# A change to a kernel

A Trainium2 kernel in Tile. Each change is traced through the code before it is run; then its result is given, and at the end why.

## The inputs

From the reference program:

~~~python
kernel_name = 'mk_prb_d2_jaxref_r8_37a456'
~~~

The reference program's inputs, by name, type and shape:

~~~text
L0_attn_x: float32 [32, 256, 128]
L0_attn_Wq: float32 [128, 128]
L0_attn_Wk: float32 [128, 128]
L0_attn_Wv: float32 [128, 128]
L0_attn_Wo: float32 [128, 128]
L0_ffn_gate_w: float32 [12, 128]
L0_ffn_expert_bias: float32 [12]
L0_ffn_w1: float32 [8, 256, 128]
L0_ffn_w2: float32 [8, 128, 256]
L1_attn_Wq: float32 [4, 128, 128]
L1_attn_Wk: float32 [4, 128, 128]
L1_attn_Wv: float32 [4, 128, 128]
L1_attn_Wg: float32 [4, 128, 128]
L1_attn_Wo: float32 [4, 128, 128]
L1_attn_W1: float32 [4, 128, 256]
L1_attn_W2: float32 [4, 256, 128]
L1_attn_ln_scale: float32 [128]
L1_attn_ln_bias: float32 [128]
L1_attn_gn_scale: float32 [4, 128]
L1_attn_gn_bias: float32 [4, 128]
L1_ffn_gate_w: float32 [8, 128]
L1_ffn_w_up: float32 [8, 384, 128]
L1_ffn_w_down: float32 [8, 128, 192]
L1_ffn_sg_gate: float32 [192, 128]
L1_ffn_sg_up: float32 [192, 128]
L1_ffn_sg_down: float32 [128, 192]
~~~

## The kernel

This version passes the check below. Parts that the changes do not touch are left out, as marked.

~~~python
from contextlib import ExitStack
import numpy as np
import concourse.bass as bass
import concourse.bass_types as bass_types
import concourse.tile as tile
from concourse import mybir
from concourse._compat import with_exitstack
from concourse.masks import make_identity
F32 = mybir.dt.float32
U32 = mybir.dt.uint32
BF16 = mybir.dt.bfloat16
AF = mybir.ActivationFunctionType
# ... lines 13 to 15 left out
P = 128
TB = 4
NTOK = TB * P
EPS = 1e-5
NEG = -1e30
H0, D0 = 16, 8
E0, EF0 = 12, 8
L1, H1, D1 = 4, 8, 16
E1, HALF = 8, 192
C_ACTIVE = 7
LATE = 4
RANKS = (10, 11, 12, 13)
LAST, BEHIND = 6, 20
HC = HALF // 2
NT = 39
class Step:
    def __init__(self, *args, **kwargs):
# ... lines 33 to 48 stand in the diff
R_ROUTE = 7
R_BACK = 6
R_FRONT = 6
# ... lines 52 to 57 stand in the diff
    def start_of(self, s):
        if any(a.end is None for a in s.after):
            return None
        start = max([self.busy.get(s.engine, 0.0), s.at] + [a.end for a in s.after])
        for tag in set(s.take):
            n = s.take.count(tag)
# ... lines 64 to 69 stand in the diff
            for run in runs:
                run, r = run if isinstance(run, tuple) else (run, [rank])
                self.heads.append([run, next(run), r])
        while self.heads and not until():
            starts = [self.start_of(h[1]) for h in self.heads]
            first = min(s for s in starts if s is not None)
            n = min(
                (n for n, s in enumerate(starts) if s is not None and s <= first + NEARLY),
                key=lambda n: (self.heads[n][2][0], n),
            )
# ... lines 80 to 85 stand in the diff
            s.end = start + s.time + s.lag
            for tag in s.drop:
                self.free[tag].append(s.end)
            self.heads[n][1] = next(run, None)
            if self.heads[n][1] is None:
                self.heads.pop(n)
@with_exitstack
def tile_two_layers(ctx: ExitStack, tc: tile.TileContext, t: dict, out: bass.AP):
    nc = tc.nc
    x = t["x"]
    NB = x.shape[0] // NTOK
    xv = x.rearrange("(b t p) d -> b p t d", t=TB, p=P)
    ov = out.rearrange("(b t p) d -> b p t d", t=TB, p=P)
    perm = ctx.enter_context(tc.tile_pool(name="perm", bufs=1))
# ... lines 100 to 103 left out
    NJ = NB * TB
# ... lines 105 to 117 left out
    def rstd_by_steps(small, ve, n, bufs=None):
        r, y, a, c = (
            small.tile([P, n], F32, tag=f"{tag}{n}", name=tag, bufs=bufs) for tag in ("rstd", "rs_y", "rs_a", "rs_c")
# ... lines 121 to 124 left out
        nc.vector.tensor_tensor(a, y, y, ALU.mult)
        nc.vector.tensor_tensor(a, a, ve, ALU.mult)
        nc.vector.scalar_tensor_tensor(c, a, -10.0 / 3.0, a, ALU.add, ALU.mult)
        nc.vector.scalar_tensor_tensor(c, c, 5.0, y, ALU.add, ALU.mult)
        nc.vector.tensor_tensor(a, c, c, ALU.mult)
        nc.vector.scalar_tensor_tensor(a, a, -0.5 * 0.375**3, ve, ALU.mult, ALU.mult)
# ... lines 131 to 137 stand in the diff
        def big(name):
            return small.tile(shape, F32, tag=f"{name}{E}", name=name)
        def one(name):
            return small.tile([P, TB], F32, tag=f"{name}_1", name=name)
# ... lines 142 to 152 left out
        lg2 = big("lg2")
        nc.vector.scalar_tensor_tensor(lg2, oh1, NEG, lg, ALU.mult, ALU.add)
        m2, _ = first_max(lg2, 1)
        d, ex = one("d"), one("ex")
        nc.vector.tensor_tensor(d, m2, m1, ALU.subtract)
# ... lines 158 to 164 stand in the diff
        nc.vector.tensor_tensor(w[:, :, 1], ex, w[:, :, 0], ALU.mult)
        return a
    def slots(tag, oh, ntile, deps):
        E = EF0
        used = ("w",) * 3 + ("a",) * 3
        a = Step("DVE", 0.7, deps, take=used)
# ... lines 171 to 181 left out
        before, total = (sums[:, i, :].rearrange("p (j e) -> p j e", e=E) for i in range(2))
        nc.tensor.matmul(sums[:, 0, :], lhsT=sortc["below"], rhs=m_, start=True, stop=True)
        nc.tensor.matmul(sums[:, 1, :], lhsT=sortc["ones"], rhs=m_, start=True, stop=True)
        def running(a, n, bufs, after, time):
            k, i = 1, 0
            while k < n:
                after = Step("DVE", time, [after])
# ... lines 189 to 228 left out
            done, sortc["tiles"], ends.unsqueeze(1).to_broadcast([P, ntile, E]), ALU.is_ge
# ... lines 230 to 241 left out
    def const(name, eng=None, pool=perm):
        src = t[name]
        dst = pool.tile(list(src.shape), F32, tag=name, name=name)
        (eng or nc.sync).dma_start(dst, src)
        return dst
    with ExitStack() as ph:
        ph.enter_context(tc.manual_schedule())
        wk = ph.enter_context(tc.tile_pool(name="work", bufs=2))
        small = ph.enter_context(tc.tile_pool(name="small", bufs=7))
        few = ph.enter_context(tc.tile_pool(name="few", bufs=2))
        both = {
            "xr": 4, "xh": 3, "xT": 4, "w": 3, "xg": 4, "sg": 2, "a": 3, "yg": 2, "yk": 4,
            "route": 3, "tile": 6,
        }
        first = {"qa": 2, "ka": 2, "q2": 2, "av": 2, "big": 10, "ot": 2, "on": 2, "oo": 2, "back": 3, "ready": 3}
        second = {
            "chain": C_ACTIVE, "X": C_ACTIVE, "va": 3, "big": 5, "qh": 3, "kh": 2, "xl": 2, "rk": 2, "kt": 2, "gT": 3, "st": 3,
            "yT": 2, "yt": 2, "yn": 2, "z": 2, "fin": 2,
        }
        home = {tag: wk for tag in both}
# ... lines 262 to 267 left out
        def buf(tag, *shape):
            if tag in psums:
                return psums[tag].tile([P, *shape], F32, tag=tag, name=f"p_{tag}")
            return home[tag].tile([P, *shape], F32, tag=tag, name=tag, bufs=count[tag])
        w = Weave()
        att = ExitStack()
        share(att, s=3, mm=2)
# ... lines 275 to 287 stand in the diff
        identb = apool.tile([P, P], BF16, tag="identb", name="identb")
        nc.vector.tensor_copy(identb, ident)
        mask = apool.tile([P, 2, P], BF16, tag="mask", name="mask")
        nc.vector.tensor_copy(mask, cbf)
        avs = []
        for i in range(2):
            va = apool.tile([P, TB, H0, 32], F32, tag=f"va{i}", name="va")
# ... lines 295 to 303 stand in the diff
        vecs = const("vecs", nc.scalar)
        gate1 = const("gate1", nc.scalar)
        desc1 = const("desc1", nc.scalar)
        ln_s, ln_b = vecs[:, 0:1], vecs[:, 1:2]
        shared = perm.tile([P, 4 * HC + 2 * P], F32, tag="shared", name="shared")
# ... lines 309 to 312 left out
        def statistics(x, dep):
# ... lines 314 to 316 left out
            mv = small.tile([P, TB, 2], F32, tag="mv", name="mv")
# ... lines 318 to 321 left out
            ve = small.tile([P, TB], F32, tag="ve", name="ve")
# ... lines 323 to 338 stand in the diff
            w = buf("w", 4 * HC + 2 * P)
# ... lines 340 to 346 stand in the diff
            a = Step("PE", 0.45, [x_], take=("mm", "xT"), drop=("xg",))
# ... lines 348 to 364 stand in the diff
            a = Step("PE", 1.72, deps, take=("s", "big"))
# ... lines 366 to 369 left out
            a = Step("ACT", 0.93, [a], drop=("s",), table="silu")
# ... lines 371 to 386 left out
        def gated(w, x, deps):
            hidden = []
            for c in range(2):
                a = Step("PE", 1.72, deps, take=("s", "sg", "a"))
                yield a
                ps = buf("s", 2, NTOK)
# ... lines 393 to 403 stand in the diff
                hidden.append(h)
# ... lines 405 to 417 left out
        def second_expert(n):
            w, xgT, deps = yield from gathered(n, lambda: rows_of[1], "ud", 4 * HC + 2 * P)
# ... lines 420 to 424 left out
        def add_experts(x, b, source, wt, dep, tail):
            g = []
            for i in range(TB):
                for k in range(2):
                    s = Step("POOL", 1.27, tail, take=("yk",) if k == 0 else (), lag=2.6)
                    yield s
                    if k == 0:
                        yk = buf("yk", 2, P)
                    nc.gpsimd.indirect_dma_start(
                        yk[:, k, :], None, ys, bass.IndirectOffsetOnAxis(ap=source()[:, b * TB + i, k : k + 1], axis=0)
# ... lines 435 to 441 stand in the diff
                        x[:, i, :], yk[:, k, :], wt[:, b * TB + i, k : k + 1], x[:, i, :], ALU.mult, ALU.add
# ... lines 443 to 470 stand in the diff
                nc.tensor.matmul(pl[:, i, :], lhsT=xnT[:, i * P : (i + 1) * P], rhs=gate0, start=True, stop=True)
            o = few.tile([P, TB, 2, E0], F32, tag="o", name="o")
            w = few.tile([P, TB, 2], F32, tag="wo", name="wo")
            def logits():
                lg = few.tile([P, TB, E0], F32, tag="lg0", name="lg0")
# ... lines 476 to 482 stand in the diff
            nc.vector.tensor_reduce(w0[:, js, :], o[:, :, :, 0:EF0], AX.X, ALU.add)
            nc.vector.tensor_tensor(w0[:, js, :], w0[:, js, :], w, ALU.mult)
            nc.vector.tensor_tensor(w, w, w0[:, js, :], ALU.subtract)
            wz = few.tile([P, TB], F32, tag="wz", name="wz")
            nc.vector.tensor_reduce(wz, w, AX.X, ALU.add)
            for i in range(TB):
# ... lines 489 to 495 stand in the diff
            yield a
# ... lines 497 to 507 stand in the diff
                for i in range(TB):
                    j = b * TB + i
                    for k in range(2):
                        s = Step() if k == 0 else marks[j]
                        yield s.be("POOL", 1.27, [l], drop=("xg",) if (i, k) == (TB - 1, 1) else (), lag=2.6)
# ... lines 513 to 547 left out
        def masked(banks, which):
            for n in range(4):
                for i in range(4):
# ... lines 551 to 554 left out
                    dst = banks[n][part, :, cols]
                    nc.tensor.matmul(
                        dst,
                        lhsT=identb[rows, rows],
                        rhs=m.unsqueeze(1).to_broadcast(list(dst.shape)),
                        start=False,
                        stop=True,
                        skip_group_check=True,
# ... lines 563 to 569 stand in the diff
            deps = []
            for c in range(2):
                a = Step("PE", 0.88, [l], take=("mm", "qa") if c == 0 else ("mm",))
                yield a
                if c == 0:
                    qa = buf("qa", 2, NTOK)
# ... lines 576 to 581 left out
            for c in range(2):
# ... lines 583 to 599 left out
                deps.append(a)
            a = Step("PE", 0.93, [l], take=("mm", "av"), drop=("xT",))
            yield a
            va, mw = avs.pop(0)
            pv = buf("mm", TB, P)
            for i in range(TB):
# ... lines 606 to 612 stand in the diff
                pv.rearrange("p t (g u d) -> p (t g) u d", u=2, d=D0),
            )
            mv = mw.rearrange("p t c (g u r) -> p t g c u r", u=2, r=16)
            q2 = None
            def carry(s):
# ... lines 618 to 623 left out
                for c in range(2):
                    for i in range(2):
                        nc.tensor.transpose(pm[:, c, i, :], mw[:, 2 * s + i, c, :], ident)
                yield carried[b][s].be("DVE", 0.62, [a], drop=("mm",) if s == 0 else ("mm", "qa"))
                q_ = slice(2 * s * P, 2 * s * P + 2 * P)
                nc.vector.tensor_tensor(
                    q2[:, :, q_], pm.rearrange("p c i n -> p c (i n)"), qa[:, :, q_], ALU.add
                )
# ... lines 632 to 638 stand in the diff
                    for gp in range(2):
# ... lines 640 to 650 left out
                for gp in range(2):
                    tops.append(Step("DVE", 1.2, [a], drop=("s",)))
                    yield tops[-1]
                    for c in range(2):
                        nc.vector.tensor_reduce(
                            mv[:, 2 * s, 2 * gp : 2 * gp + 2, c, :, 9],
                            ps[gp][:, :, 2 * c : 2 * c + 2, :],
                            AX.X,
                            ALU.max,
# ... lines 660 to 666 stand in the diff
                        for gg in range(2):
                            r = rows32(gp, gg)
                            nc.tensor.matmul(
                                ps[gp][:, gg, :, :],
                                lhsT=qa[r, c, k0 + P : k0 + 2 * P],
# ... lines 672 to 677 left out
                    for gp in range(2):
                        tops.append(Step("DVE", 1.14, [a], drop=("s",)))
                        yield tops[-1]
                        nc.vector.tensor_reduce(
                            mv[:, 2 * s + 1, 2 * gp : 2 * gp + 2, c, :, 9], ps[gp], AX.X, ALU.max, negate=True
                        )
                yield from carry(s)
                st[b] = (q2, ka, va, mw, v_)
# ... lines 686 to 692 stand in the diff
                    for gp in range(2):
                        for gg in range(2):
                            r = rows32(gp, gg)
                            if c is None:
# ... lines 697 to 721 left out
                es, deps = [], []
                for gp in range(2):
                    deps.append(Step("ACT", 0.95, [a], drop=("s",), table="exp"))
                    yield deps[-1]
                    e = buf("big", 2, 4, P)
                    nc.scalar.activation(e, ps[gp], AF.Exp)
                    es.append(e)
                return es, deps
# ... lines 730 to 736 stand in the diff
                    po = buf("mm", 2, 2 * P)
                for u in range(2):
                    for kb in range(2):
                        for j in range(4):
                            gp, gg = divmod(j, 2)
                            nc.tensor.matmul(
# ... lines 743 to 746 left out
                                else e0[0][gp][:, gg, 2 * u : 2 * u + 2, :].rearrange("p q n -> p (q n)"),
# ... lines 748 to 750 left out
                                tile_position=(0, 32 * j),
# ... lines 752 to 758 stand in the diff
                a = Step("PE", 0.45, [a], take=("mm", "on"), drop=("ot",))
# ... lines 760 to 777 left out
            def project(s, on, dep):
                a = Step("PE", 0.25, [on[1]], take=("mm", "oo"), drop=("on",))
                yield a
# ... lines 781 to 791 stand in the diff
                    nc.tensor.matmul(py[:, qt, :], lhsT=oo[:, qt, :], rhs=l0w[:, 5, :], start=True, stop=True)
                a = Step("DVE", 0.34, [a, dep], drop=("mm",))
                yield a
                dst = x[:, 2 * s : 2 * s + 2, :]
                nc.vector.tensor_tensor(dst, py, dst, ALU.add)
                return a
            po = None
            first_take = ("back",)
            yield Step("SP", 0.0, [carried[b][0]])
            q2, ka, va, mw, v_ = st[b]
            e1 = yield from scores(0)
            first_take = ()
            e0 = yield from scores(0, 0)
            yield from weigh(0, 0, e0, e1, ("big", "big"))
            e0 = yield from scores(0, 1)
            a = yield from weigh(0, 1, e0, e1, ("big",) * 4)
# ... lines 808 to 814 stand in the diff
            yield from project(0, on, l)
            yield from weigh(1, 0, f0, f1, ("big", "big", "back"))
            f0 = yield from scores(1, 1)
            a = yield from weigh(1, 1, f0, f1, ("big",) * 4 + ("ka", "q2", "av", "ready"))
# ... lines 819 to 848 stand in the diff
                nc.tensor.matmul(pl[:, i, :], lhsT=xnT[:, i * P : (i + 1) * P], rhs=gate1, start=True, stop=True)
# ... lines 850 to 855 left out
            routed[b].end = s.end
            hidden, a = yield from gated(shared, xnT, [a])
# ... lines 858 to 875 stand in the diff
            a = Step("ACT", 0.68, [a], drop=("mm",))
            yield a
            xl = buf("xl", NTOK)
            nc.scalar.activation(xl, ps, AF.Identity, scale=ln_s, bias=ln_b)
            return xl, a
        def retention(l, X, dep):
            xl, x_ = yield from normed(X, dep)
            k_ = []
            for s in range(2):
                a = Step("PE", 0.89, [x_], take=("mm", "rk", "kt") if s == 0 else ("mm", "rk"))
                yield a
                if s == 0:
                    kt = buf("kt", TB, 2, P)
                pk = buf("mm", NTOK)
                for i in range(2):
                    tok = slice((2 * s + i) * P, (2 * s + i + 1) * P)
                    nc.tensor.matmul(
                        pk[:, 2 * i * P : 2 * (i + 1) * P],
                        lhsT=xl[:, tok],
                        rhs=wr[:, l, 0:2, :].rearrange("p w n -> p (w n)"),
                        start=True,
                        stop=True,
# ... lines 898 to 904 stand in the diff
                        r[:, w, :].rearrange("p (n w) -> p n w", w=2),
                        pairs if w == 0 else pairs[:, :, ::-1],
                        turns[:, w, :].rearrange("p (n w) -> p n w", w=2),
                        ALU.mult,
# ... lines 909 to 915 left out
            a = Step("PE", 0.89, [x_], take=("mm", "va"))
# ... lines 917 to 919 left out
            for i in range(TB):
# ... lines 921 to 927 stand in the diff
                pv.rearrange("p t (g u d) -> p t g u d", u=2, d=D1),
            )
            for w in range(2):
                a = Step("PE", 0.45, k_, take=("mm", "qh" if w == 0 else "kh"))
                yield a
                pt = buf("mm", NTOK)
# ... lines 934 to 945 stand in the diff
                yield kh_[1]
                nc.vector.tensor_scalar(kh[:, 1, :], pt, masks[:, 5:6], None, ALU.mult)
            a = Step("PE", 0.87, [x_], take=("mm", "gT"), drop=("xl",))
# ... lines 949 to 955 stand in the diff
            a = Step("PE", 0.46, k_ + [v_], take=("mm", "st"))
            yield a
            pst = buf("mm", 2, P)
            vh = va.rearrange("p t (g u) (v d) -> p t g (u v) d", u=2, d=D1)[:, :, :, ::3, :]
            for s in range(2):
# ... lines 961 to 972 stand in the diff
# ... lines 973 to 1006 left out
# ... lines 1007 to 1013 stand in the diff
# ... lines 1014 to 1023 left out
                for i in range(TB):
                    for g in range(4):
                        nc.tensor.matmul(
# ... lines 1027 to 1031 left out
                            skip_group_check=True,
# ... lines 1033 to 1039 stand in the diff
            a = Step("PE", 0.45, [a], take=("mm", "yt"), drop=("yT",))
# ... lines 1041 to 1065 stand in the diff
            yn = buf("yn", TB, P)
            nc.gpsimd.tensor_tensor(
                yn.rearrange("p t (h d) -> p (t h) d", d=D1), yv, r.unsqueeze(2).to_broadcast([P, NG, D1]), ALU.mult
            )
            a = Step("PE", 0.45, [a], take=("mm", "z"), drop=("yn",))
# ... lines 1071 to 1081 left out
            nc.gpsimd.tensor_tensor(z, z, gT, ALU.mult)
            a = Step("PE", 0.89, [a], take=("mm",), drop=("z",))
            yield a
            po = buf("mm", TB, P)
            for i in range(TB):
# ... lines 1087 to 1093 stand in the diff
        def feed_forward(l, X, dep):
            xl, a = yield from normed(X, dep)
            a = Step("PE", 1.72, [a], take=("s", "big"), drop=("xl",))
# ... lines 1097 to 1107 left out
            for i in range(TB):
                for f in range(2):
                    nc.tensor.matmul(
                        py[:, i, :],
                        lhsT=hs[:, f, i * P : (i + 1) * P],
                        rhs=w2r[:, l, f, :],
# ... lines 1114 to 1125 stand in the diff
            for l in range(L1):
# ... lines 1127 to 1148 stand in the diff
        )
        carried = [[Step(), Step()] for _ in range(NB)]
        cleared, done0, done1 = ([Step() for _ in range(NT)] for _ in range(3))
        ready = {"w12": Step(), "ud": Step()}
        scattered = {name: [Step() for _ in range(NJ)] for name in ready}
        rows_of, slot_of, st = [], [], {}
# ... lines 1155 to 1169 stand in the diff
        att.close()
        share(ph, s=2, mm=4)
        cpool = ph.enter_context(tc.tile_pool(name="retention", bufs=1, side="right"))
# ... lines 1173 to 1192 stand in the diff
            nc.gpsimd.memset(va, 0.0)
            vas.append(va)
        ranks = [[RANKS[0]] for _ in range(NB)]
        w.go(
# ... lines 1197 to 1210 left out
def _constants():
# ... lines 1212 to 1214 left out
    after = np.where(p[None, :] > row, NEG, 0.0).astype(f)
# ... lines 1216 to 1222 left out
    kc = np.zeros((P, 2, 2, S), f)
# ... lines 1224 to 1235 left out
    turns = np.stack([np.stack([w * decay[:, :, None], g * w / decay[:, :, None]], 1) for w, g in (
        (np.repeat(cos[:, None], H1, 1), 1.0), (np.repeat(sin[:, None], H1, 1), -1.0))], 1)
    turns = turns.reshape(2, P, 2, 2 * P).transpose(1, 2, 0, 3).reshape(P, 2, NTOK)
    hm = (p[:, None] // D1) == (p[None, :] // D1)
    cm = (p[:, None] == p[None, :]) - ((p[:, None] // D1) == (p[None, :] // D1)) / D1
# ... lines 1241 to 1251 left out
        "tiles": np.broadcast_to(np.arange(NT, dtype=f)[:, None], (P, NT, EF0)),
# ... lines 1253 to 1312 left out
~~~

## The check

Each version is built for the chip and then run in the instruction-level simulator with its race detector on. The run must end, and the outputs must be finite and agree with the reference within bounds. A version can fail by a data race, a semaphore race, a deadlock, NaN or inf, wrong values, a read of memory that it has not written, or a refusal by the build. The simulator fills memory that was never written with NaN and refuses most reads of bytes that still belong to an earlier tile. Tile gives a tile its slot at its first write; tiles of one tag take their slots in the order in which the code first writes them, while other ready work may be reordered; a deadlock over slots is found when the kernel is built.

## Change 1, to the kernel above

~~~diff
--- before.py
+++ after.py
@@ -33,16 +33,18 @@
         self.end = None
         if args:
             self.be(*args, **kwargs)
-    def be(self, engine, time, after=(), take=(), drop=(), lag=None, table=None, at=0.0):
+    def be(self, engine, time, after=(), take=(), drop=(), lag=None, table=None, at=0.0, tiled=(False, False)):
         self.engine, self.time, self.after, self.take, self.drop, self.table = engine, time, after, take, drop, table
         self.lag = LAGS[engine] if lag is None else lag
-        self.at = at
+        self.at, self.tiled = at, tiled
         return self
 LAGS = {"PE": 0.25, "DVE": 0.15, "ACT": 0.18, "POOL": 0.12, "SP": 0.2}
 TABLE_LOAD = 1.3
+TILING = 0.095
 NEARLY = 0.05
 PACE = 10.0
 SCATTER = (2, 20)
+CLEAR = 4.0
 FINISH, SECOND = 50, 25
 R_PREP = 7
 R_FIRST = 4
@@ -52,6 +54,7 @@
 class Weave:
     def __init__(self):
         self.free, self.busy, self.table, self.heads, self.held = {}, {}, None, [], ()
+        self.tiled = False
     def give(self, buffers, at=0.0):
         for tag, n in buffers.items():
             self.free[tag] = [at] * n
@@ -64,6 +67,8 @@
             if tag in self.held or len(self.free[tag]) < n:
                 return None
             start = max(start, sorted(self.free[tag])[n - 1])
+        if s.engine == "PE" and s.tiled[0] and not self.tiled:
+            start += TILING
         return start + TABLE_LOAD if s.table not in (None, self.table) else start
     def go(self, *groups, until=lambda: False):
         for rank, runs in groups:
@@ -80,6 +85,8 @@
             run, s, _ = self.heads[n]
             start = starts[n]
             self.table = s.table or self.table
+            if s.engine == "PE":
+                self.tiled = s.tiled[1]
             for tag in s.take:
                 self.free[tag].remove(min(self.free[tag]))
             self.busy[s.engine] = start + s.time
@@ -131,7 +138,7 @@
         nc.vector.scalar_tensor_tensor(r, a, 1.5 * 0.375, c, ALU.add, ALU.mult)
         return r
     def top2(small, logits, desc, E, oh, w, dep):
-        a = Step("DVE", 2.1, [dep], drop=("mm",))
+        a = Step("DVE", 2.75, [dep], drop=("mm",))
         yield a
         lg = logits()
         shape = [P, TB, E]
@@ -158,7 +165,7 @@
         a = Step("ACT", 0.15, [a], table="exp")
         yield a
         nc.scalar.activation(ex, d, AF.Exp)
-        a = Step("DVE", 0.4, [a])
+        a = Step("DVE", 0.5, [a])
         yield a
         nc.vector.tensor_scalar(d, ex, 1.0, None, ALU.add)
         nc.vector.reciprocal(w[:, :, 0], d)
@@ -275,13 +282,16 @@
         apool = att.enter_context(tc.tile_pool(name="attention", bufs=1, side="right"))
         home.update({tag: apool for tag in first})
         count.update(first)
+        fro = ExitStack()
+        fpool = fro.enter_context(tc.tile_pool(name="front", bufs=1))
+        home["qa"] = fpool
         gate0 = const("gate0")
         ebias = const("ebias", nc.scalar)
         desc0 = const("desc0", nc.scalar)
         masks = const("masks", nc.scalar)
         l0w = const("l0w", pool=apool)
         qb = const("qb", nc.scalar, apool)
-        kc = const("kc", nc.scalar, apool)
+        kc = const("kc", nc.scalar, fpool)
         cbf = buf("big", 2, P)
         nc.scalar.dma_start(cbf, t["causal"])
         sortc = {n: const(n, nc.scalar) for n in ("below", "ones", "steps", "tiles", "part")}
@@ -295,9 +305,10 @@
             nc.gpsimd.memset(va, 0.0)
             for u in range(2):
                 nc.gpsimd.memset(va[:, :, u::2, 16 * u + D0 : 16 * u + D0 + 1], 1.0)
-            mw = apool.tile([P, TB, 2, P], F32, tag=f"mw{i}", name="mw")
+            mw = fpool.tile([P, TB, 2, P], F32, tag=f"mw{i}", name="mw")
             nc.gpsimd.memset(mw, 0.0)
             avs.append((va, mw))
+        wv = perm.tile([P, L1, P], F32, tag="wv", name="wv")
         oh = perm.tile([P, NJ, 2, EF0], F32, tag="oh", name="oh")
         w0 = perm.tile([P, NJ, 2], F32, tag="w0", name="w0")
         wt1 = perm.tile([P, NJ, 2], F32, tag="wt1", name="wt1")
@@ -323,16 +334,25 @@
             nc.vector.tensor_scalar(ve, mv[:, :, 1], EPS, None, ALU.add)
             m = small.tile([P, TB], F32, tag="m", name="m")
             nc.vector.tensor_scalar(m, mv[:, :, 0], -1.0, None, ALU.mult)
-            a = Step("POOL", 1.2, [a])
+            a = Step("POOL", 1.3, [a])
             yield a
             r = rstd(small, ve, TB)
             nc.gpsimd.tensor_tensor(m, m, r, ALU.mult)
             return m, r, a
-        def scaled(dst, x, m, r):
-            for i in range(TB):
+        def scaled(tag, x, m, r, dep):
+            a = [Step("ACT", 0.8, [dep], take=(tag,)), Step("DVE", 0.52, [dep])]
+            yield a[0]
+            dst = buf(tag, TB, P)
+            for i in range(2):
                 nc.scalar.activation(
                     dst[:, i, :], x[:, i, :], AF.Identity, scale=r[:, i : i + 1], bias=m[:, i : i + 1]
                 )
+            yield a[1]
+            for i in range(2, TB):
+                nc.vector.tensor_scalar(
+                    dst[:, i, :], x[:, i, :], r[:, i : i + 1], m[:, i : i + 1], ALU.mult, ALU.add
+                )
+            return dst, a
         def gathered(n, rows, table, width):
             w_ = Step("POOL", 1.0, [ready[table]], take=("tile", "w"), lag=4.0)
             yield w_
@@ -340,7 +360,7 @@
             nc.gpsimd.indirect_dma_start(
                 w[:, :width], None, t[table], bass.IndirectOffsetOnAxis(ap=rows()[:, n : n + 1], axis=0)
             )
-            x_ = Step("SP", 0.1, scattered[table], take=("xg",), lag=4.0)
+            x_ = Step("SP", 0.45, scattered[table], take=("xg",), lag=4.0)
             yield x_
             xg = buf("xg", TB, P)
             nc.sync.dma_start(xg, xs[n * NTOK : (n + 1) * NTOK, :].rearrange("(p i) d -> p i d", p=P))
@@ -348,17 +368,17 @@
             yield a
             ps = buf("mm", NTOK)
             turn(ps, xg)
-            a = Step("ACT", 0.53, [a], drop=("mm",))
+            a = Step("ACT", 0.57, [a], drop=("mm",))
             yield a
             xgT = buf("xT", NTOK)
             nc.scalar.copy(xgT, ps)
             return w, xgT, [w_, a]
         def stored(n, py, a, mark):
-            a = Step("DVE", 0.62, [a], drop=("mm",))
+            a = Step("DVE", 0.66, [a], drop=("mm",))
             yield a
             yg = buf("yg", TB, P)
             nc.vector.tensor_copy(yg, py)
-            yield mark.be("SP", 0.1, [a], drop=("yg", "tile"), lag=2.6)
+            yield mark.be("SP", 0.45, [a], drop=("yg", "tile"), lag=2.6)
             nc.sync.dma_start(ys[n * NTOK : (n + 1) * NTOK, :].rearrange("(p i) d -> p i d", p=P), yg)
         def first_expert(n):
             w, xgT, deps = yield from gathered(n, lambda: rows_of[0], "w12", 4 * P)
@@ -393,11 +413,11 @@
                 for f in range(2):
                     lo = (2 * f + c) * HC
                     nc.tensor.matmul(ps[:HC, f, :], lhsT=w[:, lo : lo + HC], rhs=x, start=True, stop=True)
-                a = Step("ACT", 0.5, [a], table="silu")
+                a = Step("ACT", 0.57, [a], table="silu")
                 yield a
                 sg = buf("sg", NTOK)
                 nc.scalar.activation(sg[:HC], ps[:HC, 0, :], AF.Silu)
-                a = Step("DVE", 0.62, [a], drop=("s", "sg"))
+                a = Step("DVE", 0.66, [a], drop=("s", "sg"))
                 yield a
                 h = buf("a", NTOK)
                 nc.vector.tensor_tensor(h[:HC], sg[:HC], ps[:HC, 1, :], ALU.mult)
@@ -435,7 +455,7 @@
                     )
                 g.append((s, yk))
             for i, (s, yk) in enumerate(g):
-                a = Step("DVE", 0.8, [s, dep], drop=("yk",))
+                a = Step("DVE", 0.7, [s, dep], drop=("yk",))
                 yield a
                 for k in range(2):
                     nc.vector.scalar_tensor_tensor(
@@ -443,28 +463,25 @@
                     )
             return a
         def prepare(b):
-            l = Step("SP", 0.1, take=("xr",), lag=3.5, at=PACE * b)
+            l = Step("SP", 0.45, take=("xr",), lag=3.5, at=PACE * b)
             yield l
             x = buf("xr", TB, P)
             nc.sync.dma_start(x, xv[b])
             m, r, a = yield from statistics(x, l)
-            a = Step("ACT", 0.9, [a], take=("xh",))
-            yield a
-            xn = buf("xh", TB, P)
-            scaled(xn, x, m, r)
-            yield norm0_[b].be("SP", 0.1, [a], lag=2.6)
+            xn, h = yield from scaled("xh", x, m, r, a)
+            yield norm0_[b].be("SP", 0.45, h, lag=2.6)
             nc.sync.dma_start(kept["norm0"][b], xn)
-            a = Step("PE", 0.45, [a], take=("mm", "xT"))
+            a = Step("PE", 0.45, h, take=("mm", "xT"))
             yield a
             ps = buf("mm", NTOK)
             turn(ps, xn)
-            a = Step("ACT", 0.53, [a], drop=("mm",))
+            a = Step("ACT", 0.57, [a], drop=("mm",))
             yield a
             xnT = buf("xT", NTOK)
             nc.scalar.copy(xnT, ps)
-            yield turned_[b].be("SP", 0.1, [a], lag=2.6)
+            yield turned_[b].be("SP", 0.45, [a], lag=2.6)
             nc.sync.dma_start(turned[b], xnT)
-            a = Step("PE", 0.83, [a], take=("mm",), drop=("xT",))
+            a = Step("PE", 0.9, [a], take=("mm",), drop=("xT",))
             yield a
             pl = buf("mm", TB, E0)
             for i in range(TB):
@@ -476,7 +493,7 @@
                 nc.vector.tensor_tensor(lg, pl, ebias.unsqueeze(1).to_broadcast([P, TB, E0]), ALU.add)
                 return lg
             a = yield from top2(few, logits, desc0, E0, o, w, a)
-            a = chosen[b].be("DVE", 1.8, [a], drop=("xh",))
+            a = chosen[b].be("DVE", 2.0, [a], drop=("xh",))
             yield a
             js = slice(b * TB, (b + 1) * TB)
             nc.vector.tensor_copy(oh[:, js, :, :], o[:, :, :, 0:EF0])
@@ -489,7 +506,7 @@
                 nc.vector.scalar_tensor_tensor(
                     x[:, i, :], xn[:, i, :], wz[:, i : i + 1], x[:, i, :], ALU.mult, ALU.add
                 )
-            yield with0_[b].be("SP", 0.1, [a], drop=("xr",), lag=2.6)
+            yield with0_[b].be("SP", 0.45, [a], drop=("xr",), lag=2.6)
             nc.sync.dma_start(kept["with0"][b], x)
         def zeros():
             a = Step("POOL", 0.5, take=("a",))
@@ -497,11 +514,25 @@
             zero = buf("a", NTOK)
             nc.gpsimd.memset(zero, 0.0)
             for i in range(NT):
-                yield cleared[i].be("SP", 0.1, [a], drop=("a",) if i == NT - 1 else (), lag=4.0)
+                last = ("a",) if i == NT - 1 else ()
+                yield cleared[i].be("SP", 0.45, [a], drop=last, lag=4.0, at=20.0 + CLEAR * i)
                 nc.sync.dma_start(xs[i * NTOK : (i + 1) * NTOK, :].rearrange("(p i) d -> p (i d)", p=P), zero)
+        def centre():
+            l = Step("SP", 0.9, take=("big", "big"), lag=3.0, at=25.0)
+            yield l
+            wvt, cm = buf("big", L1, P), buf("big", P)
+            nc.sync.dma_start(wvt, t["wvt"])
+            nc.sync.dma_start(cm, t["cm"])
+            a = Step("PE", 0.9, [l], take=("mm",))
+            yield a
+            pw = buf("mm", L1, P)
+            for l in range(L1):
+                nc.tensor.matmul(pw[:, l, :], lhsT=wvt[:, l, :], rhs=cm, start=True, stop=True)
+            yield Step("ACT", 0.55, [a], drop=("mm", "big", "big"))
+            nc.scalar.copy(wv, pw)
         def scatter(name, norms, stored, marks, to, dep):
             for b in range(NB):
-                l = Step("SP", 0.1, [dep, norms[b]], take=("xg",), lag=2.6)
+                l = Step("SP", 0.45, [dep, norms[b]], take=("xg",), lag=2.6)
                 yield l
                 xg = buf("xg", TB, P)
                 nc.sync.dma_start(xg, stored[b])
@@ -563,7 +594,7 @@
                         tile_position=(32 * r, 32 * i),
                     )
         def front(b):
-            l = Step("SP", 0.1, [turned_[b]], take=("ready", "xT"), lag=2.6)
+            l = Step("SP", 0.45, [turned_[b]], take=("ready", "xT"), lag=2.6)
             yield l
             xnT = buf("xT", NTOK)
             nc.sync.dma_start(xnT, turned[b])
@@ -606,7 +637,7 @@
                 nc.tensor.matmul(
                     pv[:, i, :], lhsT=xnT[:, i * P : (i + 1) * P], rhs=l0w[:, 4, :], start=True, stop=True
                 )
-            v_ = Step("ACT", 0.5, [a], drop=("mm",))
+            v_ = Step("ACT", 0.57, [a], drop=("mm",))
             yield v_
             nc.scalar.copy(
                 va.rearrange("p t (g u) (v d) -> p (t g) (u v) d", u=2, d=16)[:, :, ::3, 0:D0],
@@ -632,7 +663,7 @@
             for s in range(2):
                 k0 = 2 * s * P
                 tops = []
-                a = Step("PE", 1.4, deps, take=("s", "s"))
+                a = Step("PE", 1.37, deps, take=("s", "s"), tiled=(True, True))
                 yield a
                 ps = [buf("s", 2, 4, P) for _ in range(2)]
                 for c in range(2):
@@ -660,7 +691,7 @@
                             negate=True,
                         )
                 for c in range(2):
-                    a = Step("PE", 1.4, deps, take=("s", "s"))
+                    a = Step("PE", 1.37, deps, take=("s", "s"), tiled=(True, True))
                     yield a
                     ps = [buf("s", 2, 2, 2 * P) for _ in range(2)]
                     for gp in range(2):
@@ -686,7 +717,7 @@
         def back(b):
             def scores(s, c=None):
                 q0 = 2 * s * P
-                a = Step("PE", 1.45 if c is None else 1.4, [carried[b][s]], take=("s", "s", "big", "big") + first_take)
+                a = Step("PE", 1.45 if c is None else 1.4, [carried[b][s]], take=("s", "s", "big", "big") + first_take, tiled=(True, True))
                 yield a
                 ps = [buf("s", 2, 4, P) for _ in range(2)]
                 for n in range(4):
@@ -730,7 +761,7 @@
             def weigh(s, c, e0, e1, drop):
                 nonlocal po
                 a = Step(
-                    "PE", 1.45, e0[1] + e1[1] + [v_], take=("mm", "ot") if c == 0 else (), drop=drop
+                    "PE", 1.45, e0[1] + e1[1] + [v_], take=("mm", "ot") if c == 0 else (), drop=drop, tiled=(True, True)
                 )
                 yield a
                 if c == 0:
@@ -752,7 +783,7 @@
                             )
                 return a
             def divided(a):
-                a = Step("ACT", 0.53, [a], drop=("mm",))
+                a = Step("ACT", 0.57, [a], drop=("mm",))
                 yield a
                 oT = buf("ot", 2, 2 * P)
                 nc.scalar.copy(oT, po)
@@ -781,11 +812,11 @@
                 pt = buf("mm", 2, P)
                 for qt in range(2):
                     nc.tensor.transpose(pt[:, qt, :], on[0][:, qt, :], ident)
-                a = Step("ACT", 0.3, [a], drop=("mm",))
+                a = Step("ACT", 0.36, [a], drop=("mm",))
                 yield a
                 oo = buf("oo", 2, P)
                 nc.scalar.copy(oo, pt)
-                a = Step("PE", 0.46, [a], take=("mm",), drop=("oo",))
+                a = Step("PE", 0.54, [a], take=("mm",), drop=("oo",))
                 yield a
                 py = buf("mm", 2, P)
                 for qt in range(2):
@@ -808,7 +839,7 @@
             on = yield from divided(a)
             f1 = yield from scores(1)
             f0 = yield from scores(1, 0)
-            l = Step("SP", 0.1, [with0_[b]], take=("xr",), lag=2.6)
+            l = Step("SP", 0.45, [with0_[b]], take=("xr",), lag=2.6)
             yield l
             x = buf("xr", TB, P)
             nc.sync.dma_start(x, kept["with0"][b])
@@ -819,30 +850,27 @@
             avs.append((va, mw))
             on = yield from divided(a)
             a = yield from project(1, on, l)
-            yield mid_[b].be("SP", 0.1, [a], drop=("xr",), lag=2.6)
+            yield mid_[b].be("SP", 0.45, [a], drop=("xr",), lag=2.6)
             nc.sync.dma_start(kept["mid"][b], x)
         def route(b):
-            l = Step("SP", 0.1, [mid_[b]] + done0, take=("route", "xr"), lag=2.6)
+            l = Step("SP", 0.45, [mid_[b]] + done0, take=("route", "xr"), lag=2.6)
             yield l
             xr = buf("xr", TB, P)
             nc.sync.dma_start(xr, kept["mid"][b])
             a = yield from add_experts(xr, b, lambda: slot_of[0], w0, l, done0)
             m, r, a = yield from statistics(xr, a)
-            a = Step("ACT", 0.9, [a], take=("xh",))
-            yield a
-            xn = buf("xh", TB, P)
-            scaled(xn, xr, m, r)
-            yield normed_[b].be("SP", 0.1, [a], lag=2.6)
+            xn, h = yield from scaled("xh", xr, m, r, a)
+            yield normed_[b].be("SP", 0.45, h, lag=2.6)
             nc.sync.dma_start(kept["norm"][b], xn)
-            a = Step("PE", 0.45, [a], take=("mm", "xT"), drop=("xh",))
+            a = Step("PE", 0.45, h, take=("mm", "xT"), drop=("xh",))
             yield a
             ps = buf("mm", NTOK)
             turn(ps, xn)
-            a = Step("ACT", 0.53, [a], drop=("mm",))
+            a = Step("ACT", 0.57, [a], drop=("mm",))
             yield a
             xnT = buf("xT", NTOK)
             nc.scalar.copy(xnT, ps)
-            s = Step("PE", 0.83, [a], take=("mm",))
+            s = Step("PE", 0.9, [a], take=("mm",))
             yield s
             pl = buf("mm", TB, E1)
             for i in range(TB):
@@ -858,18 +886,15 @@
             a = Step("PE", 1.8, [a], take=("mm",), drop=("a", "a", "xT"))
             yield a
             py = downward(shared, hidden)
-            a = Step("DVE", 0.62, [a], drop=("mm",))
+            a = Step("DVE", 0.66, [a], drop=("mm",))
             yield a
             nc.vector.tensor_tensor(xr, py, xr, ALU.add)
-            yield shared_[b].be("SP", 0.1, [a], drop=("xr", "route"), lag=2.6)
+            yield shared_[b].be("SP", 0.45, [a], drop=("xr", "route"), lag=2.6)
             nc.sync.dma_start(kept["shared"][b], xr)
         def normed(X, dep):
             m, r, a = yield from statistics(X, dep)
-            a = Step("ACT", 0.9, [a], take=("xh",))
-            yield a
-            xh = buf("xh", TB, P)
-            scaled(xh, X, m, r)
-            a = Step("PE", 0.45, [a], take=("mm", "xl"), drop=("xh",))
+            xh, h = yield from scaled("xh", X, m, r, a)
+            a = Step("PE", 0.45, h, take=("mm", "xl"), drop=("xh",))
             yield a
             ps = buf("mm", NTOK)
             turn(ps, xh)
@@ -898,7 +923,7 @@
                     )
                 r = buf("rk", 2, NTOK)
                 for w in range(2):
-                    a = Step("DVE", 0.62, [a], drop=("mm",) if w == 1 else ())
+                    a = Step("DVE", 0.66, [a], drop=("mm",) if w == 1 else ())
                     yield a
                     pairs = pk.rearrange("p (n w) -> p n w", w=2)
                     nc.vector.tensor_tensor(
@@ -921,7 +946,7 @@
                 nc.tensor.matmul(
                     pv[:, i, :], lhsT=xl[:, i * P : (i + 1) * P], rhs=wv[:, l, :], start=True, stop=True
                 )
-            v_ = Step("ACT", 0.53, [a], drop=("mm",))
+            v_ = Step("ACT", 0.57, [a], drop=("mm",))
             yield v_
             nc.scalar.copy(
                 va.rearrange("p t (g u) (v d) -> p t g (u v) d", u=2, d=D1)[:, :, :, ::3, :],
@@ -934,12 +959,12 @@
                 for i in range(TB):
                     nc.tensor.transpose(pt[:, i * P : (i + 1) * P], kt[:, i, w, :], ident)
                 if w == 0:
-                    q_ = Step("ACT", 0.53, [a], drop=("mm",))
+                    q_ = Step("ACT", 0.57, [a], drop=("mm",))
                     yield q_
                     qh = buf("qh", NTOK)
                     nc.scalar.copy(qh, pt)
                     continue
-                kh_ = [Step("ACT", 0.68, [a]), Step("DVE", 0.62, [a], drop=("mm",))]
+                kh_ = [Step("ACT", 0.68, [a]), Step("DVE", 0.66, [a], drop=("mm",))]
                 yield kh_[0]
                 kh = buf("kh", 2, NTOK)
                 nc.scalar.activation(kh[:, 0, :], pt, AF.Copy, scale=masks[:, 4:5])
@@ -949,7 +974,7 @@
             yield a
             pg = buf("mm", NTOK)
             nc.tensor.matmul(pg, lhsT=wr[:, l, 2, :], rhs=xl, start=True, stop=True)
-            g_ = Step("ACT", 0.5, [a], drop=("mm",), table="silu")
+            g_ = Step("ACT", 0.57, [a], drop=("mm",), table="silu")
             yield g_
             gT = buf("gT", NTOK)
             nc.scalar.activation(gT, pg, AF.Silu)
@@ -961,12 +986,12 @@
                 nc.tensor.matmul(
                     pst[:, s, :], lhsT=kt[:, 2 * s, 1, :], rhs=vh[:, 2 * s, :, :, :], start=True, stop=True
                 )
-            st_ = Step("DVE", 0.4, [a], drop=("mm", "kt"))
+            st_ = Step("DVE", 0.35, [a], drop=("mm", "kt"))
             yield st_
             st = buf("st", 2, P)
             nc.vector.tensor_tensor(st, pst, hm.unsqueeze(1).to_broadcast([P, 2, P]), ALU.mult)
             for c in range(2):
-                a = Step("PE", 1.13, [q_] + kh_, take=("s", "s", "big", "big"))
+                a = Step("PE", 1.1, [q_] + kh_, take=("s", "s", "big", "big"), tiled=(True, True))
                 yield a
                 pss = [buf("s", 2, TB, P) for _ in range(2)]
                 for i in range(TB):
@@ -1007,7 +1032,7 @@
                 last = ("st", "qh", "kh", "va") if c == 1 else ()
                 a = Step(
                     "PE", 1.57 if c == 0 else 1.03, [m0, m1] + ([st_] if c == 0 else [a]),
-                    take=("mm", "yT") if c == 0 else (), drop=("big", "big") + last,
+                    take=("mm", "yT") if c == 0 else (), drop=("big", "big") + last, tiled=(c == 1, True),
                 )
                 yield a
                 if c == 0:
@@ -1033,7 +1058,7 @@
                             tile_position=(0, 32 * g),
                         )
             vas.append(va)
-            a = Step("ACT", 0.53, [a], drop=("mm",))
+            a = Step("ACT", 0.57, [a], drop=("mm",))
             yield a
             yT = buf("yT", TB, P)
             nc.scalar.copy(yT, py)
@@ -1041,25 +1066,21 @@
             yield a
             pt = buf("mm", NTOK)
             turn(pt, yT)
-            a = Step("ACT", 0.53, [a], drop=("mm",))
+            a = Step("ACT", 0.57, [a], drop=("mm",))
             yield a
             yt = buf("yt", TB, P)
             nc.scalar.copy(yt, pt.rearrange("p (t d) -> p t d", d=P))
             NG = TB * H1
             yv = yt.rearrange("p t (h d) -> p (t h) d", d=D1)
-            a = Step("ACT", 0.53, [a], take=("yn",))
+            a = Step("ACT", 0.57, [a], take=("yn",))
             yield a
             sq = buf("yn", NG, D1)
-            nc.scalar.activation(sq, yv, AF.Square)
-            a = Step("DVE", 0.6, [a], drop=("yn",))
+            nc.scalar.activation(sq, yv, AF.Square, scale=D1 ** -0.5)
+            a = Step("DVE", 2.75, [a], drop=("yn",))
             yield a
             va_ = small.tile([P, NG], F32, tag="va", name="va", bufs=4)
             nc.vector.tensor_reduce(va_, sq, AX.X, ALU.add)
-            a = Step("ACT", 0.2, [a])
-            yield a
-            nc.scalar.activation(va_, va_, AF.Copy, scale=1.0 / D1, bias=EPS)
-            a = Step("DVE", 1.6, [a])
-            yield a
+            nc.vector.tensor_scalar(va_, va_, EPS, None, ALU.add)
             r = rstd_by_steps(small, va_, NG, 4)
             a = Step("POOL", 1.1, [a], take=("yn",), drop=("yt",))
             yield a
@@ -1087,7 +1108,7 @@
                 nc.tensor.matmul(
                     po[:, i, :], lhsT=z[:, i * P : (i + 1) * P], rhs=wr[:, l, 3, :], start=True, stop=True
                 )
-            a = Step("DVE", 0.62, [a], drop=("mm",))
+            a = Step("DVE", 0.66, [a], drop=("mm",))
             yield a
             nc.vector.tensor_tensor(X, po, X, ALU.add)
             return a
@@ -1114,12 +1135,12 @@
                         start=(f == 0),
                         stop=(f == 1),
                     )
-            a = Step("DVE", 0.62, [a], drop=("mm",))
+            a = Step("DVE", 0.66, [a], drop=("mm",))
             yield a
             nc.vector.tensor_tensor(X, py, X, ALU.add)
             return a
         def chain(b, rank):
-            a = Step("SP", 0.1, [normed_[b]], take=("chain", "X"), lag=2.6)
+            a = Step("SP", 0.45, [normed_[b]], take=("chain", "X"), lag=2.6)
             yield a
             X = buf("X", TB, P)
             nc.sync.dma_start(X, kept["norm"][b])
@@ -1127,22 +1148,22 @@
                 rank[0] = RANKS[l] + (0 if b < NB - LAST else BEHIND)
                 a = yield from retention(l, X, a)
                 a = yield from feed_forward(l, X, a)
-            s = Step("SP", 0.1, [shared_[b] if b < NB - LATE else third_[b]], take=("xr",), drop=("chain",), lag=2.6)
+            s = Step("SP", 0.45, [shared_[b] if b < NB - LATE else third_[b]], take=("xr",), drop=("chain",), lag=2.6)
             yield s
             o = buf("xr", TB, P)
             nc.sync.dma_start(o, kept["shared"][b])
             a = Step("POOL", 1.3, [a, s], drop=("X",))
             yield a
             nc.gpsimd.tensor_tensor(o, X, o, ALU.add)
-            yield second_[b].be("SP", 0.1, [a], drop=("xr",), lag=2.6)
+            yield second_[b].be("SP", 0.45, [a], drop=("xr",), lag=2.6)
             nc.sync.dma_start(kept["shared"][b] if b < NB - LATE else ov[b], o)
         def finish(b):
-            l = Step("SP", 0.1, [(second_ if b < NB - LATE else shared_)[b]] + done1, take=("fin", "xr"), lag=2.6)
+            l = Step("SP", 0.45, [(second_ if b < NB - LATE else shared_)[b]] + done1, take=("fin", "xr"), lag=2.6)
             yield l
             o = buf("xr", TB, P)
             nc.sync.dma_start(o, kept["shared"][b])
             a = yield from add_experts(o, b, lambda: slot_of[1], wt1, l, done1)
-            yield third_[b].be("SP", 0.1, [a], drop=("xr", "fin"), lag=2.6)
+            yield third_[b].be("SP", 0.45, [a], drop=("xr", "fin"), lag=2.6)
             nc.sync.dma_start(ov[b] if b < NB - LATE else kept["shared"][b], o)
         norm0_, turned_, chosen, with0_, mid_, normed_, routed, shared_, second_, third_ = (
             [Step() for _ in range(NB)] for _ in range(10)
@@ -1155,15 +1176,22 @@
         w.give(both)
         w.give(first)
         w.go(
-            (1, [zeros()]),
+            (30, [zeros(), centre()]),
             (R_PREP, [prepare(b) for b in range(NB)]),
             (R_FIRST, [first_expert(n) for n in range(NT)]),
             (0, [(sort0(r), r) for r in [[2]]]),
             (R_ROUTE, [route(b) for b in range(NB)]),
             (R_BACK, [back(b) for b in range(NB)]),
             (R_FRONT, [front(b) for b in range(NB)]),
-            until=lambda: mid_[NB - 1].end is not None,
+            until=lambda: all(c[1].end is not None for c in carried),
         )
+        fro.close()
+        rpool = ph.enter_context(tc.tile_pool(name="weights", bufs=1))
+        wr = const("wr", pool=rpool)
+        w1r = const("w1r", pool=rpool)
+        turns = const("turns", pool=rpool)
+        w2r = const("w2r", pool=rpool)
+        w.go(until=lambda: all(m.end is not None for m in mid_))
         w.held = ("s", "mm")
         w.go(until=lambda: len(w.free["s"]) == 3 and len(w.free["mm"]) == 2)
         w.held = ()
@@ -1173,20 +1201,8 @@
         home.update({tag: cpool for tag in second})
         count.update(second)
         w.give(second, max(m.end for m in mid_))
-        turns = const("turns", pool=cpool)
         hm = const("hm", pool=cpool)
         causal = const("causal01", pool=cpool)
-        wr = const("wr", pool=cpool)
-        w1r = const("w1r", pool=cpool)
-        w2r = const("w2r", pool=cpool)
-        cm = const("cm", pool=cpool)
-        wv = cpool.tile([P, L1, P], F32, tag="wv", name="wv")
-        wvt = buf("rk", L1, P)
-        nc.sync.dma_start(wvt, t["wvt"])
-        for l in range(L1):
-            pw = buf("mm", P)
-            nc.tensor.matmul(pw, lhsT=wvt[:, l, :], rhs=cm, start=True, stop=True)
-            nc.scalar.copy(wv[:, l, :], pw)
         vas = []
         for i in range(second["va"]):
             va = cpool.tile([P, TB, H1, 32], F32, tag=f"cva{i}", name="cva")
~~~

### Trace

1. The hunks, in order.
 - `be`, `Weave`, `start_of`, `go`: add `tiled`, `TILING` and `CLEAR`, which act only on simulated times and so on emission order.
 - `top2`, `statistics`, `gathered`, `stored` and many later steps: only time numbers change.
 - Pools: a new left pool `front` holds tag `qa`, `kc` and both `mw`. `wv` moves to `perm`.
 - `scaled`: becomes a generator, with tiles 0 and 1 on ScalarE and 2 and 3 on VectorE. `prepare`, `route` and `normed` use it.
 - `zeros`: rank 30, with clears spaced by `at`.
 - `centre`: new, with two `big` tiles and one `mm` bank, writing `wv`.
 - Retention tail: `Square` takes a scale, the ScalarE Copy goes, and a VectorE add of EPS arrives.
 - Weave end: stops when all `carried` are done, closes `front`, opens `weights` for `wr, w1r, turns, w2r`, then continues. The old loads and the `wv` loop are removed.

2. `tiled`. `be` gives a default of `(False, False)`. `start_of` and `go` read `s.tiled` only for a head, and every head has been through `be`. Of a placeholder `Step()` only `.end` is read. No attribute is missing. The new times permute ready heads, while `len(self.free[tag]) < n` still guards each take.

3. `scaled`. First trip: `yield a[0]` takes `xh`, `buf(tag, TB, P)` makes the tile, and ScalarE writes `dst[:, 0]` and `dst[:, 1]`. Then `yield a[1]` comes and VectorE writes `dst[:, 2]` and `dst[:, 3]`. All four rows are written before the generator returns, hence before `turn(ps, xn)` is emitted. `r[:, i:i+1]` and `m[:, i:i+1]` are both F32 [P,1] operands. The Trainium skill's VectorE page asks two such scalars to share a dtype, which they do. The arithmetic is x*r + m, the same as Identity with scale and bias, because m holds -mean*r. The callers pass `h`, a list, as `after`, and `[a.end for a in s.after]` accepts it. Both engines read `x`, `m` and `r` and write disjoint rows of `dst`; Tile supplies the waits.

4. Do `m` and `r` now live too long for `small` with 7 buffers? The window grows by one VectorE step per run. The wait for `xh` (3 slots) was already inside the window, and only runs that hold an `xh` can sit in the added part. With 7 chains and some routes, an eighth live `m` is not excluded by a printed bound, either before or after the change. It depends on simulated times that cannot be formed here. This remains a small open risk.

5. `zeros` at rank 30: can a clear of `xs` come after a scatter into it? With NT = 39, clear 0 is at 20, clear 19 at 96 and clear 38 at 172. The `a` slot is dropped only at i = 38. `slots` starts with `take=used`, and `used` includes `("a",) * 3` while `both` gives exactly 3. So the sort cannot begin until clear 38 has been emitted, and the scatter needs the sort's result. The memset step needs only POOL at time 0, before any sort is possible. The clears need only SP and `a`, so nothing they wait for waits on the sort. No cycle, and the clears come first.

6. `centre`. `buf("big", L1, P)` is 4*128 floats = 2 KiB and `buf("big", P)` is 512 B. Both are under the 4 KiB of the `big` tile `(2, 4, P)`. The old code loaded the same `wvt` into an (L1, P) tile. `pw` is 512 floats = 2 KiB, one bank. Four matmuls each have `start=True`. The PSUM page says the later flags clear only bits of the bank, not data, and each column block is finished by one matmul, so all four blocks hold. ScalarE then copies [P, 4, 128] to `wv` of the same shape. The loop variable `l` rebinds the Step only after `Step("PE", 0.9, [l], ...)` has used it.

7. Can the two `big` slots wedge the weave? A `back` holds 2 for e1 and adds 2 for each e0, dropping 2 and then 4, so its peak is 4. `ka` is 2, dropped at the end of a back, so at most two backs are in that region, a peak of 8. With 2 for `centre`, that is 10 of 10. An expert takes `big` briefly and needs PE, ScalarE, mm and `yg` progress. `centre` itself needs one `mm`, which others return. No cycle.

8. Is `centre` finished before `att.close()`? Its load is possible at 25, when `big` is scarcely used. Its matmul competes at rank 30 for 2 `mm` slots. A tie loses, but when the other heads wait on exps or DMAs its start is the earliest and it is chosen. No `until` names it, so this is probable rather than proved. It has all of the attention phase, including the tail where fronts and prepares are exhausted. If it sits at its ScalarE step, `len(w.free["mm"]) == 2` holds the close back. Chains read `wv` only after this.

9. Is anything in `front` used after `fro.close()`? The condition is every `carried[b][1].end` set. In `go`, `s.end` is set and then `next(run, None)` emits the step's instructions before `until()` is tested, so the last `tensor_tensor(..., qa[:, :, q_], ...)` is out. After it `front` only fills `st[b]`. `mw` is written and transposed in `front`; `back` merely puts the tuple back with `avs.append((va, mw))`. A later front would pop it, but none remains. `q2` and `ka` stay in `apool`. The readers of `kc` are in left-out lines; they are not guessed.

10. Pool order. `wk`, `small` and `few` are opened before `front` on the default side, and `apool` is `side="right"`. `front` is the newest default-side SBUF pool in the printed lines, so it closes on top, and `weights` then takes that place. `att.close()` later frees the right side. The DMA into `weights` reuses bytes read by earlier instructions; Tile orders it behind their release. Those readers have already been emitted, so SP waits on nothing later in the order.

11. Space. `qa` is 2*4 KiB and `mw` 2*4 KiB, so 16 KiB plus `kc`. `weights`: `turns` 4 KiB, and from the indices `wr` about 8, `w1r` about 4 and `w2r` about 4, so 20 KiB. `kc` is [P, 2, 2, S] with S not printed; at 256 it is 4 KiB and the two pools match. In the first phase `work` is 55.5 KiB, the tags of `first` about 80 (`ka` is twice `qa`), `va` 16 and `mw` 8. With constants the sum is roughly 190 of about 208 KiB, so the 2 KiB of `wv` is small. The last phase loses `cm` and otherwise only moves tiles.

12. Retention tail. `scale=D1 ** -0.5` is 0.25, so Square gives y²/16. The reduce gives the mean square, then EPS is added: the same value as the old sum/16 + EPS. `sq` is read by the reduce within the step that drops `yn`. `va_` is now written and consumed within one step, so its 4 slots are less loaded.

13. Moved loads. `wr`, `w1r`, `turns` and `w2r` are closure names bound before the first chain runs. `wv` is bound before the weave. `hm` and `causal` stay in `cpool`. No printed reader of `cm` remains outside `centre`.

14. Weighing. No certain fault was found. The riskiest new access is the load of `weights` over `front`, closed by `until=lambda: all(c[1].end is not None for c in carried)` together with emission inside `next(run, None)`. Next is the read of `wv`, which relies on `centre` getting a bank in time. The remaining doubts are the live `m` count, `centre`'s low rank and unseen uses of `kc`. The forecast is a pass.

Verdict before the run: it passes the check (chance of passing: 80 in 100).

### Result

The version deadlocked.

~~~text
DeadlockException: Deadlock detected!
Tile yk_13032 (needed by I-13035, InstDMACopy from kernel.py::453) is waiting for a slot of tag 'yk' (without tag= or offset=, a tile's tag is its name) of pool 'work' (bufs=4); all of that tag's slots are held by yk_12883, yk_12915, yk_12956, yk_12977.
Tile m_12994 (needed by I-12995, InstTensorScalarPtr from kernel.py::336) is waiting for a slot of tag 'm' (without tag= or offset=, a tile's tag is its name) of pool 'small' (bufs=7); all of that tag's slots are held by m_12739, m_12788, m_12807, m_12841, m_12911, m_12954, m_12972.
If the tiles on a line above must be live at the same time, raise bufs= for their tag or give some of them another tag.
  line 1325, in kernel: with tile.TileContext(nc) as tc:
~~~

## Trying a fix

Step 4 left this open. The second line is its eighth live `m`: m_12994 waits at I-12995 behind seven holders of `small` (bufs=7). The first line, yk_13032 behind four, follows, since `yk` readers queue on the blocked VectorE. `ve` and `r` share that window; second-phase bound: 7+3=10.

~~~diff
--- before.py
+++ after.py
@@ -256,5 +256,7 @@
         wk = ph.enter_context(tc.tile_pool(name="work", bufs=2))
         small = ph.enter_context(tc.tile_pool(name="small", bufs=7))
+        both_routes = 3
         few = ph.enter_context(tc.tile_pool(name="few", bufs=2))
+        moments = ph.enter_context(tc.tile_pool(name="moments", bufs=C_ACTIVE + both_routes))
         both = {
             "xr": 4, "xh": 3, "xT": 4, "w": 3, "xg": 4, "sg": 2, "a": 3, "yg": 2, "yk": 4,
@@ -331,11 +333,11 @@
             for i in range(TB):
                 nc.vector.bn_aggr(mv[:, i, :], st[:, i, :])
-            ve = small.tile([P, TB], F32, tag="ve", name="ve")
+            ve = moments.tile([P, TB], F32, tag="ve", name="ve")
             nc.vector.tensor_scalar(ve, mv[:, :, 1], EPS, None, ALU.add)
-            m = small.tile([P, TB], F32, tag="m", name="m")
+            m = moments.tile([P, TB], F32, tag="m", name="m")
             nc.vector.tensor_scalar(m, mv[:, :, 0], -1.0, None, ALU.mult)
             a = Step("POOL", 1.3, [a])
             yield a
-            r = rstd(small, ve, TB)
+            r = rstd(moments, ve, TB)
             nc.gpsimd.tensor_tensor(m, m, r, ALU.mult)
             return m, r, a
~~~

At most seven chains and three routes can hold an `m` together, and before the chains `xr` allows four, so ten slots of `ve`, `m` and `r` cover every live set. These tiles are about 32 bytes each per partition, so the space grows by little. The body of `rstd` is left out; it likely allocates from the pool passed to it. Another untracked tag may still show, but a pass is likely. Chance of passing: 82 in 100.

The patched version passed the check.

The run confirms that more slots for these tiles remove the deadlock; the patched version was not run on a chip. It cures the fault, adds no order and gives up only some space. `ve` shares only part of the window: its last printed use is `rstd(moments, ve, TB)`, where `r` begins. That `rstd` allocates from that pool was a guess. Its hunk and that of `ve` are not proven alone; raising `bufs=7` of `small` is another place.

## Why change 1 failed

The deciding rule is the check's, together with the kernel's `tc.manual_schedule()`, under which each engine keeps the written order: tiles of one tag get their slots in the written order, and a deadlock over slots is found at build. `Weave` counts only tags named in a `take`, and no printed `take` names `m`. Before the change no printed bound kept the count at 7 either, but the printed reads of `m` in `scaled` were all on ScalarE. Now rows 2 and 3 read it on VectorE, the engine that writes the next `m`. If the VectorE half of a holder stands behind I-12995 in VectorE's order, that holder is not released while I-12995 waits. Seven such holders close the cycle. Whether the later VectorE half in `scaled` or the retimed steps tipped that order, no run separates.

On a chip. The build stops while the instructions are being ordered, so no program exists and nothing reaches a chip.

The trace in hindsight. The forecast of the trace was wrong. Step 4 visited the right place, but closed it as "a small open risk", saying that an eighth live `m` was "not excluded by a printed bound". Its remark that only runs with an `xh` can sit in the added part is true, but it does not limit the whole window: `m` is written before `take=(tag,)`, so a run waiting for one of 3 `xh` slots already holds an `m`. The step weighed only the length of the window, and missed that the added part puts a read of `m` on the engine that must write the next one.

A bound was printable, and it lay above 7: `C_ACTIVE = 7` chains plus `"route": 3`, the prepares being over by then. The patched version gives `m` that many slots. Nothing in the weave keeps the count at 7.

Step 2 is true as far as it goes, but its guard `len(self.free[tag]) < n` covers only tags named in `take`, so it does not show that permuting heads is harmless for tags such as `m`. Steps 4 and 14 had the fault in hand and ranked it as a doubt.

To carry over. When a change splits a step or retimes a hand-written weave, list the tags that no `take` counts, and compare their `bufs` with the number of runs that the gates admit between first write and last read. Where that number is larger, it is a deadlock only if every release that the waiting write could use depends on that write or on work queued behind it, so look at which engines the last reads are on and what stands ahead of them there.
